# A change to a kernel

A Trainium2 kernel in raw Bass. Each change is traced through the code before it is run; then its result is given, and at the end why.

## The inputs

From the reference program:

~~~python
kernel_name = 'mk_adaln_ffn_d1_seqx_r8_5d811b'
~~~

The reference program's inputs, by name, type and shape:

~~~text
x: float32 [128, 32, 256]
itok_B_1_198: int32 [128]
L0_cond_weights: float32 [200, 32, 32]
L0_ffn_gate_w: float32 [256, 8]
L0_ffn_up_w: float32 [256, 1024]
L0_ffn_down_w: float32 [1024, 256]
L0_ffn_expert_weight: float32 [256, 256]
L0_ffn_ln_gamma: float32 [256]
L0_ffn_ln_beta: float32 [256]
~~~

## The kernel

This version passes the check below.

~~~python
from contextlib import ExitStack
import concourse.bass as bass
from concourse import mybir
P = 128
ROWS_B, C, T, D = 128, 32, 256, 32
INTER, NEXP = 1024, 8
EPS = 1e-5
Q = P // C
GROUPS = ROWS_B // Q
TILES = 4
BLOCKS = GROUPS // TILES
TOK = TILES * P
K = T // P
CH = INTER // P
EG = T + NEXP
UPB = 4
HALF = CH // 2
UP_PARTS = 2
UP_COLS = INTER // UP_PARTS
DOWN_PARTS = 4
DOWN_CH = CH // DOWN_PARTS
WARM = 26
def adaln_ffn(nc, x, cond, cond_w, gate_w, up_w, down_w, expert_w, gamma, beta, out):
    f32, f32r, i32, bf16 = mybir.dt.float32, mybir.dt.float32r, mybir.dt.int32, mybir.dt.bfloat16
    ALU, ACT = mybir.AluOpType, mybir.ActivationFunctionType
    x_rows = x.rearrange("b c t -> (b c) t").rearrange("(g p) t -> p g t", p=P)
    out_rows = out.rearrange("b c t -> (b c) t").rearrange("(g p) t -> p g t", p=P)
    up_rows = up_w.rearrange("(k p) i -> p k i", p=P)
    table = cond_w.rearrange("s c d -> s (c d)")
    ctx = ExitStack()
    with ctx:
        def sb(name, shape, dt=f32):
            return ctx.enter_context(nc.sbuf_tensor(name, shape, dt))
        def bank(name):
            return ctx.enter_context(nc.psum_tensor(name, [P, 512], f32))
        def sem(name):
            return ctx.enter_context(nc.semaphore(name))
        up_hi = sb("up_hi", [P, K, INTER], f32r)
        up_lo = sb("up_lo", [P, K, INTER], f32r)
        down_hl = sb("down_hl", [P, CH, 2, T], f32r)
        eg_hi = sb("eg_hi", [P, K, EG], f32r)
        eg_lo = sb("eg_lo", [P, K, EG], f32r)
        eg_raw = sb("eg_raw", [P, K, EG])
        gamma_b = sb("gamma_b", [P, T])
        beta_b = sb("beta_b", [P, T])
        x_sb = sb("x_sb", [P, GROUPS, T])
        wd = sb("wd", [P, GROUPS, P])
        cond_col = sb("cond_col", [P, 1], i32)
        warm = sb("warm", [P, 512], bf16)
        hid_hi = sb("hid_hi", [P, 2, K, TOK], f32r)
        hid_lo = sb("hid_lo", [P, 2, K, TOK], f32r)
        relu = sb("relu", [P, 2, TOK])
        square = sb("square", [P, 2, TOK])
        sq_hi = sb("sq_hi", [P, 2, CH, TOK], f32r)
        sq_lo = sb("sq_lo", [P, 2, CH, TOK], f32r)
        top8 = sb("top8", [P, 8])
        scale = sb("scale", [P, 2])
        moe = sb("moe", [P, 2, TILES, T])
        y_half = sb("y_half", [P, T])
        y = sb("y", [P, 2, T])
        stats = sb("stats", [P, 6])
        meanvar = sb("meanvar", [P, 2, 2])
        var_eps = sb("var_eps", [P, 2])
        minus_half = sb("minus_half", [P, 1])
        rstd = sb("rstd", [P, 2])
        result = sb("result", [P, 2, TILES, T])
        result_flat = result[:, :, :, :].rearrange("p a b t -> p (a b t)")
        up_raw = result_flat.rearrange("p (k i) -> p k i", k=K)
        down_raw = result_flat.rearrange("p (c t) -> p c t", c=CH)
        moe_flat = moe[:, :, :, :].rearrange("p a b t -> p (a b t)")
        w_first = moe_flat[0:TILES * Q, 0:C * D]
        w_all = moe_flat[:, C * D:2 * C * D]
        first_dram = nc.dram_tensor("w_first_by_batch", [TILES * Q, C * D], f32, kind="Internal").ap()
        all_dram = nc.dram_tensor("w_by_batch", [ROWS_B, C * D], f32, kind="Internal").ap()
        first_by_q = first_dram.rearrange("(g q) (c d) -> q c g d", q=Q, c=C)
        all_by_q = all_dram.rearrange("(g q) (c d) -> q c g d", q=Q, c=C)
        up_ps = [bank(f"up_ps{n}") for n in range(UPB)]
        hid_ps = bank("hid_ps")
        moe_ps = bank("moe_ps")
        down_ps = [bank(f"down_ps{n}") for n in range(2)]
        x_landed = [sem(f"x_landed{j}") for j in range(BLOCKS)]
        up_landed = [sem(f"up_landed{n}") for n in range(UP_PARTS)]
        cond_landed, down_landed, eg_landed, ln_landed = map(
            sem, ("cond_landed", "down_landed", "eg_landed", "ln_landed"))
        first_gathered, all_gathered, first_written, all_written = map(
            sem, ("first_gathered", "all_gathered", "first_written", "all_written"))
        wd_landed = [sem("wd_landed_block0"), sem("wd_landed_block1"), sem("wd_landed_rest")]
        result_moved = [sem("result_moved_even"), sem("result_moved_odd")]
        warm_ready, consts_ready = map(sem, ("warm_ready", "consts_ready"))
        wd_zeroed = [sem("wd_zeroed_block0"), sem("wd_zeroed_rest")]
        up_hi_ready, up_lo_ready, down_hi_ready, down_lo_ready, eg_hi_ready, eg_lo_ready = map(
            sem, ("up_hi_ready", "up_lo_ready", "down_hi_ready", "down_lo_ready", "eg_hi_ready", "eg_lo_ready"))
        hid_done, up_done, moe_done, down_done = map(sem, ("hid_done", "up_done", "moe_done", "down_done"))
        hid_hi_done, relu_done, sq_hi_done, moe_scaled = map(
            sem, ("hid_hi_done", "relu_done", "sq_hi_done", "moe_scaled"))
        hid_lo_done, square_done, top8_done, scale_done = map(
            sem, ("hid_lo_done", "square_done", "top8_done", "scale_done"))
        y_half_done, y_done, bn_done, stats_done, var_eps_done, centred, result_done = map(
            sem, ("y_half_done", "y_done", "bn_done", "stats_done", "var_eps_done", "centred", "result_done"))
        sq_lo_done, xb_done, rstd_done = map(sem, ("sq_lo_done", "xb_done", "rstd_done"))
        def wait(eng, s, count):
            if count > 0:
                eng.wait_ge(s, count)
        def groups(j):
            return slice(TILES * j, TILES * j + TILES)
        def up_cols(part):
            return slice(UP_COLS * part, UP_COLS * (part + 1))
        def down_chunks(part):
            return slice(DOWN_CH * part, DOWN_CH * (part + 1))
        def round_at(j):
            return (4, 6) if j == 0 else (2, 4)
        def round_bank(j, k):
            return moe_ps if j == 0 and k == 1 else hid_ps
        def last_tile(j, t):
            return j == BLOCKS - 1 and t == TILES - 1
        block = ctx.enter_context(nc.Block())
        @block.sync
        def _(sp):
            sp.dma_start(cond_col[:, :], cond.rearrange("(b o) -> b o", o=1)).then_inc(cond_landed, 16)
            sp.dma_start(x_sb[:, groups(0), :], x_rows[:, groups(0), :]).then_inc(x_landed[0], 16)
            sp.dma_start(up_raw[:, :, up_cols(0)], up_rows[:, :, up_cols(0)]).then_inc(up_landed[0], 16)
            sp.wait_ge(first_gathered, 16)
            sp.dma_start(first_dram, w_first).then_inc(first_written, 16)
            sp.dma_start(up_raw[:, :, up_cols(1)], up_rows[:, :, up_cols(1)]).then_inc(up_landed[1], 16)
            sp.wait_ge(wd_zeroed[0], 1)
            sp.wait_ge(first_written, 16)
            for q in range(Q):
                sp.dma_start(wd[C * q:C * q + C, groups(0), D * q:D * q + D], first_by_q[q]) \
                    .then_inc(wd_landed[0], 16)
            sp.dma_start(eg_raw[:, :, 0:T], expert_w.rearrange("(k p) h -> p k h", p=P)).then_inc(eg_landed, 16)
            sp.dma_start(eg_raw[:, :, T:EG], gate_w.rearrange("(k p) e -> p k e", p=P)).then_inc(eg_landed, 16)
            sp.wait_ge(all_gathered, 16)
            sp.dma_start(all_dram, w_all).then_inc(all_written, 16)
            sp.dma_start(x_sb[:, groups(1), :], x_rows[:, groups(1), :]).then_inc(x_landed[1], 16)
            sp.wait_ge(wd_zeroed[1], 1)
            sp.wait_ge(all_written, 16)
            for q in range(Q):
                sp.dma_start(wd[C * q:C * q + C, groups(1), D * q:D * q + D], all_by_q[q, :, groups(1), :]) \
                    .then_inc(wd_landed[1], 16)
            sp.wait_ge(up_lo_ready, UP_PARTS)
            sp.dma_start(down_raw[:, :, :], down_w.rearrange("(c p) h -> p c h", p=P)).then_inc(down_landed, 16)
            later = slice(2 * TILES, GROUPS)
            for q in range(Q):
                sp.dma_start(wd[C * q:C * q + C, later, D * q:D * q + D], all_by_q[q, :, later, :]) \
                    .then_inc(wd_landed[2], 16)
            sp.dma_start(beta_b[:, :], beta.rearrange("(o t) -> o t", o=1).to_broadcast([P, T])) \
                .then_inc(ln_landed, 16)
            sp.dma_start(gamma_b[:, :], gamma.rearrange("(o t) -> o t", o=1).to_broadcast([P, T])) \
                .then_inc(ln_landed, 16)
            for j in range(2, BLOCKS):
                sp.dma_start(x_sb[:, groups(j), :], x_rows[:, groups(j), :]).then_inc(x_landed[j], 16)
            for j in range(BLOCKS - 1):
                sp.wait_ge(result_done, TILES * j + TILES)
                sp.dma_start(out_rows[:, groups(j), :], result[:, j % 2, :, :]).then_inc(result_moved[j % 2], 16)
            for t in range(TILES):
                n = TILES * (BLOCKS - 1) + t
                sp.wait_ge(result_done, n + 1)
                sp.dma_start(out_rows[:, n:n + 1, :], result[:, 1, t:t + 1, :]).then_inc(result_moved[1], 16)
            sp.wait_ge(result_moved[0], 16 * (BLOCKS // 2))
            sp.wait_ge(result_moved[1], 16 * (BLOCKS // 2 - 1 + TILES))
        @block.tensor
        def _(pe):
            def conditioning(j, k):
                if k == 0:
                    pe.wait_ge(x_landed[j], 16)
                    pe.wait_ge(wd_landed[min(j, 2)], 16 * Q)
                if j > 0:
                    pe.wait_ge(hid_lo_done, K * j + k)
                for t in range(TILES):
                    g = TILES * j + t
                    mm = pe.matmul(round_bank(j, k)[:, P * t:P * t + P], x_sb[:, g, P * k:P * k + P], wd[:, g, :],
                                   start=True, stop=True)
                mm.then_inc(hid_done, 1)
            def up(j, c):
                if j == 0 and c % (CH // UP_PARTS) == 0:
                    pe.wait_ge(up_hi_ready, c // (CH // UP_PARTS) + 1)
                if c == 0:
                    pe.wait_ge(hid_hi_done, K * j + 1)
                wait(pe, square_done, CH * j + c - UPB + 1)
                dst, par = up_ps[c % UPB][:, :], j % 2
                def product(w, k, h, n):
                    return pe.matmul(dst, w[:, k, P * c:P * c + P], h[:, par, k, :], start=(n == 0),
                                     stop=(n == 3 * K - 1))
                product(up_hi, 0, hid_hi, 0)
                if j == 0 and c % (CH // UP_PARTS) == 0:
                    pe.wait_ge(up_lo_ready, c // (CH // UP_PARTS) + 1)
                product(up_lo, 0, hid_hi, 1)
                if c == 0:
                    pe.wait_ge(hid_hi_done, K * j + 2)
                product(up_hi, 1, hid_hi, 2)
                product(up_lo, 1, hid_hi, 3)
                if c == 0:
                    pe.wait_ge(hid_lo_done, K * j + 1)
                product(up_hi, 0, hid_lo, 4)
                if c == 0:
                    pe.wait_ge(hid_lo_done, K * j + 2)
                product(up_hi, 1, hid_lo, 5).then_inc(up_done, 1)
            def down(j, t, half):
                n = TILES * j + t
                if half == 0:
                    wait(pe, y_done, n - 1)
                if j == 0 and t == 0:
                    pe.wait_ge(down_hi_ready, DOWN_PARTS // 2 * (half + 1))
                    pe.wait_ge(down_lo_ready, DOWN_PARTS // 2 * (half + 1))
                if t == 0:
                    pe.wait_ge(sq_hi_done, CH * j + HALF * (half + 1))
                    pe.wait_ge(sq_lo_done, CH * j + HALF * (half + 1))
                dst, par = down_ps[t % 2], j % 2
                for c in range(HALF * half, HALF * half + HALF):
                    a_hi = sq_hi[:, par, c, P * t:P * t + P]
                    a_lo = sq_lo[:, par, c, P * t:P * t + P]
                    if last_tile(j, t):
                        pe.matmul(dst[:, 0:T], a_hi, down_hl[:, c, 0, :], start=(c == 0), stop=False)
                        pe.matmul(dst[:, 0:T], a_hi, down_hl[:, c, 1, :], start=False, stop=False)
                        mm = pe.matmul(dst[:, 0:T], a_lo, down_hl[:, c, 0, :], start=False, stop=(c == CH - 1))
                    else:
                        pe.matmul(dst[:, :], a_hi, down_hl[:, c, :, :].rearrange("p s t -> p (s t)"),
                                  start=(c == 0), stop=False)
                        mm = pe.matmul(dst[:, T:2 * T], a_lo, down_hl[:, c, 0, :], start=False, stop=(c == CH - 1))
                if half == 1:
                    mm.then_inc(down_done, 1)
            def experts(j, t):
                if j == 0 and t == 0:
                    pe.wait_ge(eg_hi_ready, 1)
                    pe.wait_ge(eg_lo_ready, 1)
                wait(pe, moe_scaled, TILES * j + t)
                dst, par = moe_ps[:, 0:EG], j % 2
                for k in range(K):
                    a_hi = hid_hi[:, par, k, P * t:P * t + P]
                    a_lo = hid_lo[:, par, k, P * t:P * t + P]
                    pe.matmul(dst, a_hi, eg_lo[:, k, :], start=(k == 0), stop=False)
                    pe.matmul(dst, a_lo, eg_hi[:, k, :], start=False, stop=False)
                    mm = pe.matmul(dst, a_hi, eg_hi[:, k, :], start=False, stop=(k == K - 1))
                mm.then_inc(moe_done, 1)
            pe.wait_ge(warm_ready, 1)
            for _ in range(WARM):
                pe.matmul(up_ps[0][:, :], warm[:, 0:P], warm[:, :], start=True, stop=True)
            conditioning(0, 0)
            conditioning(0, 1)
            for j in range(BLOCKS + 1):
                for c in range(CH):
                    if j < BLOCKS:
                        up(j, c)
                    if j > 0:
                        down(j - 1, c // 2, c % 2)
                    if j < BLOCKS and c % 2 == 1:
                        experts(j, c // 2)
                    if j + 1 < BLOCKS and c in round_at(j):
                        conditioning(j + 1, round_at(j).index(c))
        @block.scalar
        def _(act):
            def hidden(j, k):
                act.wait_ge(hid_done, K * j + k + 1)
                act.activation(hid_hi[:, j % 2, k, :], round_bank(j, k)[:, :], ACT.Copy).then_inc(hid_hi_done, 1)
            def scale_moe(j, t):
                n = TILES * j + t
                act.wait_ge(scale_done, n + 1)
                act.activation(moe[:, j % 2, t, :], moe_ps[:, 0:T], ACT.Copy, scale=scale[:, t % 2:t % 2 + 1]) \
                    .then_inc(moe_scaled, 1)
            def rectify(j, c):
                n = CH * j + c
                act.wait_ge(up_done, n + 1)
                wait(act, square_done, n - 1)
                act.activation(relu[:, c % 2, :], up_ps[c % UPB][:, :], ACT.Relu).then_inc(relu_done, 1)
                act.wait_ge(relu_done, n + 1)
                act.activation(sq_hi[:, j % 2, c, :], relu[:, c % 2, :], ACT.Square).then_inc(sq_hi_done, 1)
            def split_up(part):
                act.wait_ge(up_landed[part], 16)
                act.activation(up_hi[:, :, up_cols(part)], up_raw[:, :, up_cols(part)], ACT.Copy) \
                    .then_inc(up_hi_ready, 1)
            def split_down(part):
                if part == 0:
                    act.wait_ge(down_landed, 16)
                act.activation(down_hl[:, down_chunks(part), 0, :], down_raw[:, down_chunks(part), :], ACT.Copy) \
                    .then_inc(down_hi_ready, 1)
            split_up(0)
            split_up(1)
            act.wait_ge(eg_landed, 32)
            act.activation(eg_hi[:, :, :], eg_raw[:, :, :], ACT.Copy).then_inc(eg_hi_ready, 1)
            hidden(0, 0)
            hidden(0, 1)
            for j in range(BLOCKS):
                for c in range(CH):
                    if c % 2 == 0 and c > 0:
                        scale_moe(j, c // 2 - 1)
                    if c == 0 and j > 0:
                        scale_moe(j - 1, TILES - 1)
                    if j + 1 < BLOCKS and c - 1 in round_at(j):
                        hidden(j + 1, round_at(j).index(c - 1))
                    rectify(j, c)
                    if j == 0 and c >= CH - DOWN_PARTS:
                        split_down(c - (CH - DOWN_PARTS))
            scale_moe(BLOCKS - 1, TILES - 1)
        @block.vector
        def _(dve):
            def hidden(j, k):
                dve.wait_ge(hid_hi_done, K * j + k + 1)
                dve.tensor_tensor(hid_lo[:, j % 2, k, :], round_bank(j, k)[:, :],
                                  hid_hi[:, j % 2, k, :].bitcast(f32), ALU.subtract).then_inc(hid_lo_done, 1)
            def square_up(j, c):
                n = CH * j + c
                dve.wait_ge(relu_done, n + 1)
                wait(dve, sq_lo_done, n - 1)
                dve.scalar_tensor_tensor(square[:, c % 2, :], up_ps[c % UPB][:, :], 0.0, relu[:, c % 2, :],
                                         ALU.max, ALU.mult).then_inc(square_done, 1)
            def gate(j, t):
                n = TILES * j + t
                dve.wait_ge(moe_done, n + 1)
                dve.max(top8[:, :], moe_ps[:, T:EG]).then_inc(top8_done, 1)
                dve.wait_ge(top8_done, n + 1)
                wait(dve, moe_scaled, n - 1)
                dve.tensor_scalar(scale[:, t % 2:t % 2 + 1], top8[:, 0:1], top8[:, 1:2], None, ALU.add) \
                    .then_inc(scale_done, 1)
            def total(j, t):
                n = TILES * j + t
                dve.wait_ge(down_done, n + 1)
                dve.wait_ge(moe_scaled, n + 1)
                if last_tile(j, t):
                    dve.tensor_tensor(y[:, t % 2, :], down_ps[t % 2][:, 0:T], moe[:, j % 2, t, :], ALU.add) \
                        .then_inc(y_done, 1)
                else:
                    dve.tensor_tensor(y_half[:, :], down_ps[t % 2][:, T:2 * T], moe[:, j % 2, t, :], ALU.add) \
                        .then_inc(y_half_done, 1)
                    dve.wait_ge(y_half_done, n + 1)
                    dve.tensor_tensor(y[:, t % 2, :], down_ps[t % 2][:, 0:T], y_half[:, :], ALU.add) \
                        .then_inc(y_done, 1)
                dve.wait_ge(y_done, n + 1)
                dve.bn_stats(stats[:, :], y[:, t % 2, :]).then_inc(bn_done, 1)
            def moments(j, t):
                n = TILES * j + t
                dve.wait_ge(bn_done, n + 1)
                dve.bn_aggr(meanvar[:, t % 2, :], stats[:, :]).then_inc(stats_done, 1)
                dve.wait_ge(stats_done, n + 1)
                dve.tensor_scalar(var_eps[:, t % 2:t % 2 + 1], meanvar[:, t % 2, 1:2], EPS, None, ALU.add) \
                    .then_inc(var_eps_done, 1)
                dve.scalar_tensor_tensor(y[:, t % 2, :], y[:, t % 2, :], meanvar[:, t % 2, 0:1], gamma_b[:, :],
                                         ALU.subtract, ALU.mult).then_inc(centred, 1)
            def finish(j, t):
                n = TILES * j + t
                dve.wait_ge(centred, n + 1)
                dve.wait_ge(rstd_done, n + 1)
                if t == 0:
                    dve.wait_ge(xb_done, 2 * j + 2)
                    wait(dve, result_moved[j % 2], 16 * (j // 2))
                dve.scalar_tensor_tensor(result[:, j % 2, t, :], y[:, t % 2, :], rstd[:, t % 2:t % 2 + 1],
                                         x_sb[:, TILES * j + t, :], ALU.mult, ALU.add).then_inc(result_done, 1)
            def split_up(part):
                dve.wait_ge(up_hi_ready, part + 1)
                dve.tensor_tensor(up_lo[:, :, up_cols(part)], up_raw[:, :, up_cols(part)],
                                  up_hi[:, :, up_cols(part)].bitcast(f32), ALU.subtract).then_inc(up_lo_ready, 1)
            def split_down(part):
                dve.wait_ge(down_hi_ready, part + 1)
                dve.tensor_tensor(down_hl[:, down_chunks(part), 1, :], down_raw[:, down_chunks(part), :],
                                  down_hl[:, down_chunks(part), 0, :].bitcast(f32), ALU.subtract) \
                    .then_inc(down_lo_ready, 1)
            dve.memset(warm[:, :], 1.0).then_inc(warm_ready, 1)
            dve.memset(wd[:, groups(0), :], 0.0).then_inc(wd_zeroed[0], 1)
            split_up(0)
            split_up(1)
            dve.wait_ge(eg_hi_ready, 1)
            dve.tensor_tensor(eg_lo[:, :, :], eg_raw[:, :, :], eg_hi[:, :, :].bitcast(f32), ALU.subtract) \
                .then_inc(eg_lo_ready, 1)
            hidden(0, 0)
            hidden(0, 1)
            for j in range(BLOCKS + 1):
                for c in range(CH):
                    if j + 1 < BLOCKS and c - 1 in round_at(j):
                        hidden(j + 1, round_at(j).index(c - 1))
                    if j < BLOCKS:
                        square_up(j, c)
                    if j > 0 and c % 2 == 1:
                        if j == 1 and c == 1:
                            dve.wait_ge(ln_landed, 32)
                        total(j - 1, c // 2)
                    if j < BLOCKS and c % 2 == 1:
                        gate(j, c // 2)
                    if j > 0 and c % 2 == 1:
                        moments(j - 1, c // 2)
                        finish(j - 1, c // 2)
                    if j == 0 and c >= CH - DOWN_PARTS:
                        split_down(c - (CH - DOWN_PARTS))
        @block.gpsimd
        def _(pool):
            def split_square(j, c):
                n = CH * j + c
                pool.wait_ge(square_done, n + 1)
                pool.wait_ge(sq_hi_done, n + 1)
                pool.tensor_tensor(sq_lo[:, j % 2, c, :], square[:, c % 2, :], sq_hi[:, j % 2, c, :].bitcast(f32),
                                   ALU.subtract).then_inc(sq_lo_done, 1)
            def add_beta(j, half):
                pool.wait_ge(hid_done, K * j + K)
                if j == 0 and half == 0:
                    pool.wait_ge(ln_landed, 32)
                part = slice(TILES * j + 2 * half, TILES * j + 2 * half + 2)
                pool.tensor_tensor(x_sb[:, part, :], x_sb[:, part, :],
                                   beta_b[:, :].unsqueeze(1).to_broadcast([P, 2, T]), ALU.add).then_inc(xb_done, 1)
            def inverse_std(j, t):
                n = TILES * j + t
                pool.wait_ge(var_eps_done, n + 1)
                pool.tensor_tensor(rstd[:, t % 2:t % 2 + 1], var_eps[:, t % 2:t % 2 + 1], minus_half[:, :], ALU.pow) \
                    .then_inc(rstd_done, 1)
            pool.memset(minus_half[:, :], -0.5).then_inc(consts_ready, 1)
            pool.wait_ge(cond_landed, 16)
            pool.indirect_dma_start(
                out=w_first, out_offset=None, in_=table,
                in_offset=bass.IndirectOffsetOnAxis(ap=cond_col[0:TILES * Q, 0:1], axis=0)) \
                .then_inc(first_gathered, 16)
            pool.indirect_dma_start(
                out=w_all, out_offset=None, in_=table,
                in_offset=bass.IndirectOffsetOnAxis(ap=cond_col[:, 0:1], axis=0)).then_inc(all_gathered, 16)
            pool.memset(wd[:, TILES:GROUPS, :], 0.0).then_inc(wd_zeroed[1], 1)
            pool.wait_ge(consts_ready, 1)
            for j in range(BLOCKS + 1):
                for c in range(CH):
                    if j < BLOCKS:
                        split_square(j, c)
                    if j < BLOCKS and c in (CH - 4, CH - 2):
                        add_beta(j, (c - CH + 4) // 2)
                    if j > 0 and c % 2 == 1:
                        inverse_std(j - 1, c // 2)
_INS = ["x", "itok_B_1_198", "L0_cond_weights", "L0_ffn_gate_w", "L0_ffn_up_w", "L0_ffn_down_w",
        "L0_ffn_expert_weight", "L0_ffn_ln_gamma", "L0_ffn_ln_beta"]
_OUT = ((ROWS_B, C, T), "float32")
def kernel(**inputs):
    import numpy as _np
    import concourse.bacc as _bacc
    from concourse import mybir as _mybir
    from concourse.bass_utils import run_bass_kernel_spmd as _run
    nc = _bacc.Bacc("TRN2", target_bir_lowering=False, num_devices=1)
    arrays, args = {}, []
    for name in _INS:
        a = _np.ascontiguousarray(inputs[name])
        arrays[f"in_{name}_dram"] = a
        args.append(nc.dram_tensor(f"in_{name}_dram", a.shape, _mybir.dt.from_np(a.dtype), kind="ExternalInput").ap())
    shape, dtype = _OUT
    args.append(nc.dram_tensor("out_0_dram", shape, _mybir.dt.from_np(_np.dtype(dtype)), kind="ExternalOutput").ap())
    adaln_ffn(nc, *args)
    r = _run(nc, [arrays], core_ids=[0])
    return r.results[0]["out_0_dram"]
~~~

## The check

Each version is built for the chip and then run in the instruction-level simulator with its race detector on. The run must end, and the outputs must be finite and agree with the reference within bounds. A version can fail by a data race, a semaphore race, a deadlock, NaN or inf, wrong values, a read of memory that it has not written, or a refusal by the build. The simulator fills memory that was never written with NaN and refuses most reads of bytes that still belong to an earlier tile. The race detector takes semaphore waits and drains, with what follows from them, as order. Queue order serves between TensorE's matmuls and transposes, except in the row-tile case below; on another engine it does not order a compute instruction's write after an earlier compute instruction's read, whatever the distance. It also counts as data races, when nothing orders them, two engines on one PSUM bank and 32-partition quadrant, reads included; two matmuls from different row tiles of one tiling mode into one bank and quadrant; and two Pool instructions in which different Q7 cores both read or both write the same 16 partitions, the cores being counted from each operand's start partition. A wait on an engine's compute instruction covers its earlier compute instructions. Most reads of SBUF or PSUM bytes last written under another tensor's name are refused, padding included.

## Change 1, to the kernel above

~~~diff
--- before.py
+++ after.py
@@ -13,7 +13,8 @@
 K = T // P
 CH = INTER // P
 EG = T + NEXP
-UPB = 4
+UPB = 3
+PAIR = P // 2
 HALF = CH // 2
 UP_PARTS = 2
 UP_COLS = INTER // UP_PARTS
@@ -75,7 +76,7 @@
         first_by_q = first_dram.rearrange("(g q) (c d) -> q c g d", q=Q, c=C)
         all_by_q = all_dram.rearrange("(g q) (c d) -> q c g d", q=Q, c=C)
         up_ps = [bank(f"up_ps{n}") for n in range(UPB)]
-        hid_ps = bank("hid_ps")
+        hid_ps = ctx.enter_context(nc.psum_tensor("hid_ps", [P, 2, K, TILES, PAIR], f32))
         moe_ps = bank("moe_ps")
         down_ps = [bank(f"down_ps{n}") for n in range(2)]
         x_landed = [sem(f"x_landed{j}") for j in range(BLOCKS)]
@@ -108,9 +109,11 @@
         def down_chunks(part):
             return slice(DOWN_CH * part, DOWN_CH * (part + 1))
         def round_at(j):
-            return (4, 6) if j == 0 else (2, 4)
-        def round_bank(j, k):
-            return moe_ps if j == 0 and k == 1 else hid_ps
+            return 4 if j == 0 else 2
+        def hid_sum(k):
+            return hid_ps[:, :, k, :, :].rearrange("p h t n -> p t h n")
+        def hid_to(buf, j, k):
+            return buf[:, j % 2, k, :].rearrange("p (t h n) -> p t h n", t=TILES, h=2)
         def last_tile(j, t):
             return j == BLOCKS - 1 and t == TILES - 1
         block = ctx.enter_context(nc.Block())
@@ -160,27 +163,29 @@
             sp.wait_ge(result_moved[1], 16 * (BLOCKS // 2 - 1 + TILES))
         @block.tensor
         def _(pe):
-            def conditioning(j, k):
-                if k == 0:
-                    pe.wait_ge(x_landed[j], 16)
-                    pe.wait_ge(wd_landed[min(j, 2)], 16 * Q)
-                if j > 0:
-                    pe.wait_ge(hid_lo_done, K * j + k)
-                for t in range(TILES):
-                    g = TILES * j + t
-                    mm = pe.matmul(round_bank(j, k)[:, P * t:P * t + P], x_sb[:, g, P * k:P * k + P], wd[:, g, :],
-                                   start=True, stop=True)
+            def conditioning(j):
+                pe.wait_ge(x_landed[j], 16)
+                pe.wait_ge(wd_landed[min(j, 2)], 16 * Q)
+                wait(pe, hid_lo_done, K * j)
+                for k in range(K):
+                    for t in range(TILES):
+                        g = TILES * j + t
+                        for h in range(2):
+                            rows = slice(PAIR * h, PAIR * h + PAIR)
+                            mm = pe.matmul(hid_ps[:, h, k, t, :], x_sb[rows, g, P * k:P * k + P],
+                                           wd[rows, g, rows], start=True, stop=True)
                 mm.then_inc(hid_done, 1)
             def up(j, c):
+                n = CH * j + c
                 if j == 0 and c % (CH // UP_PARTS) == 0:
                     pe.wait_ge(up_hi_ready, c // (CH // UP_PARTS) + 1)
                 if c == 0:
                     pe.wait_ge(hid_hi_done, K * j + 1)
-                wait(pe, square_done, CH * j + c - UPB + 1)
-                dst, par = up_ps[c % UPB][:, :], j % 2
-                def product(w, k, h, n):
-                    return pe.matmul(dst, w[:, k, P * c:P * c + P], h[:, par, k, :], start=(n == 0),
-                                     stop=(n == 3 * K - 1))
+                wait(pe, square_done, n - UPB + 1)
+                dst, par = up_ps[n % UPB][:, :], j % 2
+                def product(w, k, h, i):
+                    return pe.matmul(dst, w[:, k, P * c:P * c + P], h[:, par, k, :], start=(i == 0),
+                                     stop=(i == 3 * K - 1))
                 product(up_hi, 0, hid_hi, 0)
                 if j == 0 and c % (CH // UP_PARTS) == 0:
                     pe.wait_ge(up_lo_ready, c // (CH // UP_PARTS) + 1)
@@ -235,8 +240,7 @@
             pe.wait_ge(warm_ready, 1)
             for _ in range(WARM):
                 pe.matmul(up_ps[0][:, :], warm[:, 0:P], warm[:, :], start=True, stop=True)
-            conditioning(0, 0)
-            conditioning(0, 1)
+            conditioning(0)
             for j in range(BLOCKS + 1):
                 for c in range(CH):
                     if j < BLOCKS:
@@ -245,13 +249,13 @@
                         down(j - 1, c // 2, c % 2)
                     if j < BLOCKS and c % 2 == 1:
                         experts(j, c // 2)
-                    if j + 1 < BLOCKS and c in round_at(j):
-                        conditioning(j + 1, round_at(j).index(c))
+                    if j + 1 < BLOCKS and c == round_at(j):
+                        conditioning(j + 1)
         @block.scalar
         def _(act):
             def hidden(j, k):
-                act.wait_ge(hid_done, K * j + k + 1)
-                act.activation(hid_hi[:, j % 2, k, :], round_bank(j, k)[:, :], ACT.Copy).then_inc(hid_hi_done, 1)
+                act.wait_ge(hid_done, j + 1)
+                act.activation(hid_to(hid_hi, j, k), hid_sum(k), ACT.Copy).then_inc(hid_hi_done, 1)
             def scale_moe(j, t):
                 n = TILES * j + t
                 act.wait_ge(scale_done, n + 1)
@@ -261,7 +265,7 @@
                 n = CH * j + c
                 act.wait_ge(up_done, n + 1)
                 wait(act, square_done, n - 1)
-                act.activation(relu[:, c % 2, :], up_ps[c % UPB][:, :], ACT.Relu).then_inc(relu_done, 1)
+                act.activation(relu[:, c % 2, :], up_ps[n % UPB][:, :], ACT.Relu).then_inc(relu_done, 1)
                 act.wait_ge(relu_done, n + 1)
                 act.activation(sq_hi[:, j % 2, c, :], relu[:, c % 2, :], ACT.Square).then_inc(sq_hi_done, 1)
             def split_up(part):
@@ -285,8 +289,8 @@
                         scale_moe(j, c // 2 - 1)
                     if c == 0 and j > 0:
                         scale_moe(j - 1, TILES - 1)
-                    if j + 1 < BLOCKS and c - 1 in round_at(j):
-                        hidden(j + 1, round_at(j).index(c - 1))
+                    if j + 1 < BLOCKS and c - 1 - round_at(j) in range(K):
+                        hidden(j + 1, c - 1 - round_at(j))
                     rectify(j, c)
                     if j == 0 and c >= CH - DOWN_PARTS:
                         split_down(c - (CH - DOWN_PARTS))
@@ -295,13 +299,13 @@
         def _(dve):
             def hidden(j, k):
                 dve.wait_ge(hid_hi_done, K * j + k + 1)
-                dve.tensor_tensor(hid_lo[:, j % 2, k, :], round_bank(j, k)[:, :],
-                                  hid_hi[:, j % 2, k, :].bitcast(f32), ALU.subtract).then_inc(hid_lo_done, 1)
+                dve.tensor_tensor(hid_to(hid_lo, j, k), hid_sum(k), hid_to(hid_hi, j, k).bitcast(f32),
+                                  ALU.subtract).then_inc(hid_lo_done, 1)
             def square_up(j, c):
                 n = CH * j + c
                 dve.wait_ge(relu_done, n + 1)
                 wait(dve, sq_lo_done, n - 1)
-                dve.scalar_tensor_tensor(square[:, c % 2, :], up_ps[c % UPB][:, :], 0.0, relu[:, c % 2, :],
+                dve.scalar_tensor_tensor(square[:, c % 2, :], up_ps[n % UPB][:, :], 0.0, relu[:, c % 2, :],
                                          ALU.max, ALU.mult).then_inc(square_done, 1)
             def gate(j, t):
                 n = TILES * j + t
@@ -364,8 +368,8 @@
             hidden(0, 1)
             for j in range(BLOCKS + 1):
                 for c in range(CH):
-                    if j + 1 < BLOCKS and c - 1 in round_at(j):
-                        hidden(j + 1, round_at(j).index(c - 1))
+                    if j + 1 < BLOCKS and c - 1 - round_at(j) in range(K):
+                        hidden(j + 1, c - 1 - round_at(j))
                     if j < BLOCKS:
                         square_up(j, c)
                     if j > 0 and c % 2 == 1:
@@ -388,7 +392,7 @@
                 pool.tensor_tensor(sq_lo[:, j % 2, c, :], square[:, c % 2, :], sq_hi[:, j % 2, c, :].bitcast(f32),
                                    ALU.subtract).then_inc(sq_lo_done, 1)
             def add_beta(j, half):
-                pool.wait_ge(hid_done, K * j + K)
+                pool.wait_ge(hid_done, j + 1)
                 if j == 0 and half == 0:
                     pool.wait_ge(ln_landed, 32)
                 part = slice(TILES * j + 2 * half, TILES * j + 2 * half + 2)
~~~

### Trace

1. The diff, hunk by hunk.
- Constants: `UPB` 4→3, new `PAIR` = 64.
- `hid_ps` becomes `[P, 2, K, TILES, PAIR]` f32.
- `round_at` returns one number. `round_bank` is gone, and `hid_sum` and `hid_to` are new.
- `conditioning(j)` does both k and splits the 128 contraction rows into two halves, with one `hid_done` increment per block.
- `up`, `rectify` and `square_up` index `up_ps[n % UPB]`.
- The PE prologue and loop call `conditioning` once per block.
- ACT `hidden` waits `hid_done` at `j + 1`. ACT and DVE `hidden` use the new views and run at c = round_at+1 and round_at+2.
- `add_beta` waits `hid_done` at `j + 1`.

2. PSUM space and layout. `hid_ps` holds 2·2·4·64 = 1024 fp32 = 4096 bytes per partition, which is two banks. The total is 3 + 2 + 1 + 2 = 8 banks, all of PSUM. With three up banks before it, `hid_ps` starts on a bank edge. Stride of h is 2·4·64 = 512 fp32, exactly one bank. So h picks the bank, while k = 0 takes columns 0–255 and k = 1 takes columns 256–511 of both banks. This matters in step 7.

3. Is the split product right? `wd` has non-zero blocks only at rows 32q..32q+31, columns 32q..32q+31. Rows 0–63 feed columns 0–63 and rows 64–127 feed columns 64–127; the off-diagonal halves are zero. Each `wd[rows, g, rows]` is 64×64 and `x_sb[rows, g, ...]` is 64×128, giving an output of 128 partitions × 64. Element (t, h, n) goes to token column 128t + 64h + n through `hid_to`, the old order. Values are preserved.

4. Do two row tiles meet in one bank? h = 0 starts at partition 0 and h = 1 at partition 64, so they are different row tiles. They write `hid_ps[:, 0, ...]` and `hid_ps[:, 1, ...]`, separate banks by step 2. Each matmul is start and stop, so clearing bits bank-wide loses no sum. The last matmul carries the increment; the Trainium skill's TensorE page says matmuls complete in program order, and the check lets a wait cover earlier instructions. This place holds.

5. Operand legality. `hid_sum(k)` has free dims t (step 64, 4), h (step 512, 2), n (step 1, 64): three free dimensions and one partition dimension. It reads across two banks; the skill's advanced details page permits reading multiple PSUM banks with one instruction. The DVE subtract has one PSUM input and one SBUF input, with matching shapes [128, 4, 2, 64]. The output goes to f32r SBUF as before.

6. The ring of three up banks. For n = 3, PE waits `square_done` ≥ 1, so square 0, the last reader of bank 0, is finished. n = 8 (j = 1, c = 0) uses bank 2 and waits for 6, covering n = 5. n = 63 waits for 61, covering n = 60, in the same bank 0. Each square follows its ReLU read through `relu_done`. Does a three-deep ring deadlock? `up(0, 2)` needs no wait, and `up(0, 3)` needs square 0, which needs only up 0 and ReLU 0. The ring advances.

7. Who touches the `hid_ps` banks in the prologue? ACT runs `hidden(0, 0)` then `hidden(0, 1)`. Both wait only `act.wait_ge(hid_done, j + 1)`, i.e. 1, which the single increment of `conditioning(0)` meets for both. DVE runs `hidden(0, 0)` after `dve.wait_ge(hid_hi_done, K * j + k + 1)` = 1, which ACT's first copy posts.
 After that post, DVE's `hidden(0, 0)` reads columns 0–255 of both banks, while ACT's `hidden(0, 1)` reads columns 256–511 of both banks. Does anything make ACT wait for `hid_lo_done` 1? Only PE waits on `hid_lo_done`. In the old code the k = 1 round of block 0 lay in `moe_ps`, so the two reads used different banks. The new ACT stream has no instruction between its two copies. The other direction is open too: DVE's first subtract waits for value 1, not 2. Two engines read one bank and all four quadrants without order. Disjoint columns do not help: the skill's PSUM page says reads against reads collide in one bank × quadrant.

8. Do later blocks have the same gap? For j = 0→1, `conditioning(1)` is at c = 4, and `hidden(1, 0)` at c = 5 and `hidden(1, 1)` at c = 6. Before ACT's `hidden(1, 1)` comes `scale_moe(0, 2)`, waiting `scale_done` ≥ 3. That comes from `gate(0, 2)` at DVE c = 5, behind DVE's `hidden(1, 0)`. So order exists there. For j ≥ 1, hidden runs at c = 3 and 4; `scale_moe(j, 1)` before the c = 4 copy needs `gate(j, 1)` at DVE c = 3, again after DVE's k = 0 subtract. The steady state closes by this incidental wait; only the prologue lacks it.

9. The remaining places. `conditioning(j)` waits `hid_lo_done` ≥ 2j, so both subtractions of the previous block, and through `hid_hi_done` the ACT reads, precede its writes. For j = 7 that is 14, reached by block 6's k = 1. `add_beta(0, 0)` waits `hid_done` ≥ 1, covering all sixteen matmuls that read `x_sb` of block 0. `add_beta(7, …)` needs 8, the final count. `hid_done` has one incrementer, PE. PE's c = 0 `hid_hi_done` and `hid_lo_done` waits, 2j+1 and 2j+2, match two increments per block. No cycle appears, since `hidden` precedes the same c's rectify or square and `conditioning(j+1)` was issued at an earlier c.

10. Weighing. Arithmetic, space, ring depth and counts hold. The fault is in block 0: ACT's `hidden(0, 1)` and DVE's `hidden(0, 0)` read both `hid_ps` banks with no wait between them, both released at about the same moment, so an overlap is expected as well as unordered. The check counts this as a data race. It is met before any output is compared, and the forecast is a PSUM bank conflict.

Verdict before the run: it fails with a data race (chance of passing: 4 in 100).

### Result

The version failed with a data race.

~~~text
PsumBankConflict: PSUM bank conflict (core 0): DVE READ(hid_ps) and the earlier Activation READ(hid_ps) both use PSUM bank 3, partitions 0-31, and nothing orders them: the earlier instruction is Activation instruction #5 and engine DVE is only synchronized with Activation instructions through #4.
Prior Instruction I-1596 : ACT Activation wait:S[hid_done]>=1 out=[dt.float32r@hid_hi_set+512:[[2048, 128], [1, 512]]] in=[dt.float32@hid_ps_set+256:[[1024, 128], [64, 4], [512, 2], [1, 64]], 0, 1, 0] func=ActivationFunctionType.Copy  update:S[hid_hi_done]++1
Current Instruction I-2023 : DVE TensorTensor wait:S[hid_hi_done]>=1 out=[dt.float32r@hid_lo_set:[[2048, 128], [1, 512]]] in=[dt.float32@hid_ps_set:[[1024, 128], [64, 4], [512, 2], [1, 64]], dt.float32@hid_hi_set:[[2048, 128], [1, 512]]] op=AluOpType.subtract  update:S[hid_lo_done]++1
~~~

## Trying a fix

Step 7 found this fault: I-1596, reading from offset 256, is ACT's `hidden(0, 1)`, and I-2023 is DVE's `hidden(0, 0)`, whose `hid_hi_done` >= 1 reaches only Activation #4, not #5, in bank 3. ACT must wait for that subtract.

~~~diff
--- before.py
+++ after.py
@@ -256,4 +256,5 @@
             def hidden(j, k):
                 act.wait_ge(hid_done, j + 1)
+                wait(act, hid_lo_done, K * j + k)
                 act.activation(hid_to(hid_hi, j, k), hid_sum(k), ACT.Copy).then_inc(hid_hi_done, 1)
             def scale_moe(j, t):
~~~

ACT's k = 1 copy now waits for count 2j + 1, posted by DVE's k = 0 subtract, which needs only the k = 0 copy. Copies and subtracts alternate in every block, without a cycle. For k = 0 the count 2j is already implied by `conditioning(j)`. DVE alone increments `hid_lo_done`, in order. The two banks per row half and the three-deep ring keep their order; a fault hidden behind the first remains the smaller risk. Chance of passing: 92 in 100.

The patched version passed the check.

The run confirms that ordering ACT's k = 1 copy after DVE's k = 0 subtract removes the conflict, and that no second fault was hidden behind it; the patched version was not run on a chip. The patch cures the fault and gives up the overlap of that copy with that subtract in block 0. Later blocks already had this order through `scale_moe`. The k = 0 wait adds none. The layout is one bank per row half, two banks in all, not "two banks per row half".

## Why change 1 failed

The deciding rule is in the check and in the Trainium skill's PSUM page: ACT and DVE may not use one PSUM bank and quadrant at once, reads and disjoint columns included. Before the change, `round_bank` put block 0's k = 1 round in `moe_ps`, so these two reads used different banks. The page measured `PSUM_COLLISION` and mostly wrong data for colliding reads; a chip would meet this if the two reads overlap, which is likely here but was not run.

The trace in hindsight. Step 7 decided it. Step 2's layout, recounted, gives 1024 fp32 and two banks. Step 8 recounts correctly: `scale_moe(0, 2)` waits for 3, posted by `gate(0, 2)` after DVE's k = 0 subtract, and `scale_moe(j, 1)` does the same for later blocks. Step 6's waits of 6 and 61 and step 9's 14 also hold. The patched version keeps the three-bank ring, the row-tile split into two banks and the single `hid_done` increment per block, which settles those doubts for the check, not for the chip.

To carry over. When a PSUM buffer is re-laid so that two logical slices share a bank, list for each pair of accesses, reads or writes, by two different engines among PE, ACT and DVE the banks and 32-partition quadrants touched, and where both are shared the waits that order the pair, prologue included, since disjoint columns and read-only access do not prevent a conflict.
